# A change to a kernel

A Trainium2 kernel in Tile. Each change is traced through the code before it is run; then its result is given, and at the end why.

## The kernel

This version passes the check below. Parts that the changes do not touch are left out, as marked.

~~~python
from contextlib import ExitStack, contextmanager
from functools import partial
import numpy as np
import concourse.bass as bass
import concourse.tile as tile
from concourse import mybir
from concourse._compat import with_exitstack
from concourse.masks import make_identity
F32 = mybir.dt.float32
I32 = mybir.dt.int32
AF = mybir.ActivationFunctionType
ALU = mybir.AluOpType
AX = mybir.AxisListType
PSUM = bass.MemoryType.PSUM
P = 128
S = 512
D = 256
S2 = 64
NT = S // P
KC = D // P
NEG = -1.0e30
LN_EPS = 1e-5
PE = mybir.EngineType.PE
ALL = {PE, mybir.EngineType.Activation, mybir.EngineType.DVE, mybir.EngineType.Pool}
SLOT = 2048
TILES = 2
def _pipeline(units, stages, later=None, pieces=1):
    units = list(units)
    stages = [s if isinstance(s, tuple) else (k, s) for k, s in enumerate(stages)]
    for step in range(len(units) + max(k for k, _ in stages)):
        for k, stage in stages:
            if 0 <= step - k < len(units):
                stage(*units[step - k])
        for _ in range(pieces):
            if later:
                later.pop(0)()
    while later:
        later.pop(0)()
@with_exitstack
def decoder_kernel(ctx: ExitStack, tc: tile.TileContext, a: dict, out: bass.AP):
    nc = tc.nc
    NB = a["x"].shape[0]
    NE = a["mo_w1"].shape[0]
    REGION = NB * S
    ETILES = REGION // P
    DOUBLES, SINGLES = 2 * REGION // (TILES * P), NE - 1
    EARLY = 2 * (REGION - S) // (TILES * P) - (NE - 1)
    ROW = D + NE + 1
    pe, act, dve, pool, sp = nc.tensor, nc.scalar, nc.vector, nc.gpsimd, nc.sync
    const = ctx.enter_context(tc.tile_pool(name="const", bufs=1))
    ring = ctx.enter_context(tc.tile_pool(name="ring", bufs=8))
    work = ctx.enter_context(tc.tile_pool(name="work", bufs=2))
    pp = {}
    @contextmanager
    def psum(name, s, t, o):
        pool_of = partial(tc.tile_pool, space=PSUM, reuse_waits="tile")
        with (
            pool_of(name=f"ps_s{name}", bufs=s) as pp["s"],
            pool_of(name=f"ps_t{name}", bufs=t) as pp["t"],
            pool_of(name=f"ps_o{name}", bufs=o) as pp["o"],
        ):
            pp["one"] = o == 1
            yield
    def phase(name):
        return tc.tile_pool(name=name, bufs=2, side="right", reuse_waits="tile")
    def slot(name):
        return ring.tile([P, SLOT], F32, tag="slot", name=name)
    def s_tile(name):
        return pp["s"].tile([P, 2, 512], F32, tag="s", name=name)
    def t_tile(name):
        return pp["t"].tile([P, 4, P], F32, tag="t", name=name)
    def o_tile(name):
        return pp["o"].tile([P, 512], F32, tag="o", name=name)
    def u_tile(name):
        return t_tile(name).rearrange("p i n -> p (i n)") if pp["one"] else o_tile(name)
    n_evac = [0]
    def evac(dst, src):
        n_evac[0] += 1
        if n_evac[0] % 2:
            dve.tensor_copy(dst, src)
        else:
            act.copy(dst, src)
    ident = const.tile([P, P], F32, name="ident")
    make_identity(nc, ident)
    mhalf = const.tile([P, NT], F32, name="mhalf")
    pool.memset(mhalf, -0.5)
    one = const.tile([1, 1], F32, name="one")
    pool.memset(one, 1.0)
    row16 = const.tile([P, 4], F32, name="row16")
# ... lines 90 to 93 left out
    aug = const.tile([P, 1], F32, name="aug")
    dve.tensor_reduce(aug, row16, AX.X, ALU.add)
    noaug = const.tile([P, 1], F32, name="noaug")
    dve.tensor_scalar(noaug, aug, -1.0, 1.0, ALU.mult, ALU.add)
    xs = [const.tile([P, NT, D], F32, name=f"x{b}") for b in range(NB)]
    def load_x(b):
        sp.dma_start(out=xs[b], in_=a["x"][b].rearrange("(i p) d -> p i d", p=P))
    load_x(0)
    def rows(w):
        return w.rearrange("(c p) n -> p c n", p=P)
# ... lines 104 to 113 left out
    wo0 = const.tile([P, KC, D], F32, name="wo0")
# ... lines 115 to 130 left out
    wup = slot("wup").rearrange("p (c n) -> p c n", c=KC)
# ... lines 132 to 134 left out
    upb = const.tile([P, 8], F32, name="upb")
    sp.dma_start(out=upb, in_=a["ff_upb"].rearrange("(c p) -> p c", p=P))
    dnb = const.tile([P, D], F32, name="dnb")
    dnb2 = work.tile([P, D], F32, tag="r", name="dnb2", bufs=1)
# ... lines 139 to 141 left out
    bo1 = const.tile([P, D], F32, name="bo1")
    sp.dma_start(out=bo1, in_=a["xa_bo"].partition_broadcast(P))
    ctxT = const.tile([P, KC, NB * S2], F32, name="ctxT")
    sp.dma_start(out=ctxT, in_=rows(a["ctxT"]))
    small = const.tile([P, 16], F32, name="small")
    sp.dma_start(out=small, in_=a["small"])
    hmask, rev = small[:, 0:8], small[:, 8:16]
    def transposed(dst, src, width=D):
        for c in range(width // P):
            t = t_tile("tT")
            for i in range(NT):
                pe.transpose(t[:, i, :], src[:, i, c * P : (c + 1) * P], ident)
            evac(dst[:, c, :], t.rearrange("p i n -> p (i n)"))
    def x_transposed(b):
        xT = work.tile([P, KC, S], F32, tag="xT", name="xT")
        transposed(xT, xs[b])
        return xT
    def normed(dst, r, on_act=False, then=None):
        st = work.tile([P, NT, 6], F32, tag="st", name="st")
        mv = work.tile([P, NT, 2], F32, tag="mv", name="mv")
        ve = work.tile([P, NT], F32, tag="ve", name="ve")
        rs = work.tile([P, NT], F32, tag="rs", name="rs")
        for i in range(NT):
            dve.bn_stats(st[:, i, :], r[:, i, :])
            dve.bn_aggr(mv[:, i, :], st[:, i, :])
        dve.tensor_scalar(ve, mv[:, :, 1], LN_EPS, None, ALU.add)
        pool.tensor_tensor(rs, ve, mhalf, ALU.pow)
        def scaling(held=lambda instruction: instruction):
            if on_act:
                dve.scalar_tensor_tensor(ve, mv[:, :, 0], -1.0, rs, ALU.mult, ALU.mult)
            for i in range(NT):
                if on_act:
                    held(
                        act.activation(dst[:, i, :], r[:, i, :], AF.Identity, bias=ve[:, i : i + 1], scale=rs[:, i : i + 1])
                    )
                    continue
                dve.tensor_scalar(
                    dst[:, i, :], r[:, i, :], mv[:, i, 0:1], rs[:, i : i + 1], ALU.subtract, ALU.mult
                )
        if then is None:
            scaling()
        else:
            then.append(scaling)
    def r_tile():
        return work.tile([P, NT, D], F32, tag="r", name="r", bufs=1)
    def project_and_norm(b, lhs, w, n, plus, later=None):
        r = r_tile()
        def piece(i2):
# ... lines 190 to 208 left out
    def p_tile(n=S, bufs=3):
        return ph.tile([P, 2, n], F32, tag="p", name="p", bufs=bufs)
    def pt_tile(bufs=2):
        return ph.tile([P, 2, NT, P], F32, tag="pt", name="pt", bufs=bufs)
    def col(name, n):
        return work.tile([P, n], F32, tag=name, name=name, bufs=4)
    def masked_softmax(s, p, m, n, scale, sums, at):
        nm = col("nm", 2)
        for j in range(2):
# ... lines 218 to 232 left out
    def probs_transposed(p, pt, n):
        for j in range(2):
            t = t_tile("tP")
            for k in range(n):
                pe.transpose(t[:, k, :], p[:, j, k * P : (k + 1) * P], ident)
            evac(pt[j], t[:, 0:n, :])
    def butterfly_ops(bfly, bias_row, ahead=4):
        def in_turn(*operands):
            tc.keep_in_program_order(pool.tensor_tensor(*operands))
        def coef(name, k, at, rows_):
            w = bfly.tile([P, 512], F32, tag="coef", name="coef", bufs=ahead + 1)
            sp.dma_start(out=w[0:rows_], in_=a[name][k, at].partition_broadcast(rows_))
            return w
        def stage(name, k, ys, cross):
# ... lines 247 to 249 left out
            for y, rows_, n in ys:
                v = y.rearrange("p c (k two s) -> p c k two s", two=2, s=stride)
                va, vb = [[v[:, c, :, j, :] for c in range(n)] for j in range(2)]
                def temp(name):
                    t = bfly.tile([P, KC, 512], F32, tag=name, name=name, bufs=1)
                    return [t[0:rows_, c].rearrange("p (k s) -> p k s", s=stride) for c in range(n)]
                def scaled_by(dst, src, w, rows_=rows_):
                    in_turn(dst, src, w[0:rows_].rearrange("p (k s) -> p k s", s=stride), ALU.mult)
# ... lines 258 to 264 left out
        def stages():
            row = bias_row.unsqueeze(1)
            for k in range(10):
                yield from stage("ff_upw", k, ((wup, P, KC), (row, 1, 1)), (1, 2))
            for k in reversed(range(10)):
                yield from stage("ff_dnw", k, ((wdnT, P, KC),), (2, 1))
        waiting, coefs, last = [], 0, None
        for fetch, run, mult in stages():
            waiting.append((fetch and fetch(), run, mult))
            coefs += fetch is not None
            while coefs == ahead:
                w, run, mult = waiting.pop(0)
                if w is not None:
                    last, coefs = w, coefs - 1
                run(*([last] if mult else []))
                yield
        for w, run, mult in waiting:
            last = w if w is not None else last
            run(*([last] if mult else []))
            yield
    live = {}
    def qk_tiles():
        q = ph.tile([P, S], F32, tag="q", name="q")
        k = ph.tile([P, S], F32, tag="k", name="k")
        return q, k
    def l0_prepare(b):
        def turn(c):
            if c == 0:
                live["xT", b] = work.tile([P, KC, S], F32, tag="xT", name="xT")
            t = t_tile("tT")
            for i in range(NT):
                pe.transpose(t[:, i, :], xs[b][:, i, c * P : (c + 1) * P], ident)
            act.copy(live["xT", b][:, c, :], t.rearrange("p i n -> p (i n)"))
        def latent():
            xT = live["xT", b]
            latT = work.tile([P, S], F32, tag="lat", name="lat")
            o = t_tile("o_lat").rearrange("p i n -> p (i n)")
            for k in range(KC):
                pe.matmul(o[0:64, :], lhsT=wlat[:, k, :], rhs=xT[:, k, :], start=(k == 0), stop=(k == KC - 1))
            act.copy(latT[0:64, :], o[0:64, :])
            live["lat", b] = latT
# ... lines 306 to 322 left out
    def l0_project(b, g):
        xT, latT = live["xT", b], live["lat", b]
        q, k = qk_tiles()
        s = s_tile("s_qk")
        for c in range(KC):
            pe.matmul(s[:, 0, :], lhsT=wq0[:, c, g * P : (g + 1) * P], rhs=xT[:, c, :], start=(c == 0), stop=(c == KC - 1))
        pe.matmul(s[:, 1, :], lhsT=wupk[:, g * P : (g + 1) * P], rhs=latT[0:64, :], start=True, stop=True)
        act.copy(q, s[:, 0, :])
        act.activation(k, s[:, 1, :], AF.Identity, bias=aug)
        live["qk", b, g] = q, k
        live["mx", b, g] = col("mx", 16).rearrange("p (i j) -> p i j", i=NT)
        live["diag", b, g] = diags[g % 2]
# ... lines 335 to 367 left out
    def l0_shift(b, g):
# ... lines 369 to 377 left out
        made = []
        for name, x, tab in (("kr", k, rise), ("kf", k, fall), ("qf", q, fall), ("qr", q, rise)):
            t = ph.tile([P, S], F32, tag=name, name=name)
# ... lines 381 to 383 left out
    def l0_probs(b, g, kt):
# ... lines 385 to 398 left out
        for s in s2:
            pt = ph.tile([P, 2, S], F32, tag="pt", name="pt", bufs=3)
# ... lines 401 to 403 left out
    def l0_values(b, g, kt):
# ... lines 405 to 417 left out
        if kt == NT - 1:
            oT = ph.tile([P, S], F32, tag="oT", name="oT", bufs=1)
# ... lines 420 to 422 left out
    def l0_finish(b, g):
        if g == 0:
            live["att", b] = work.tile([P, NT, D], F32, tag="att", name="att")
        oT, att = live.pop(("oT", b, g)), live["att", b]
# ... lines 427 to 432 left out
        dve.tensor_tensor(
            att[:, :, g * 64 : (g + 1) * 64].rearrange("p i (h n) -> p i h n", h=4),
            t[:, :, :, 0:16],
            rsum.unsqueeze(3).to_broadcast([P, NT, 4, 16]),
            ALU.mult,
        )
    def l0_output(b):
        made = {}
        def turn(c):
            if c == 0:
                if b == NB - 1:
                    made["aT"] = work.tile([P, KC, S], F32, tag="xT", name="aT")
                else:
                    made["aT"] = ph.tile([P, KC, S], F32, tag="aT", name="aT", bufs=1)
            aT = made["aT"]
            t = t_tile("tT")
            for i in range(NT):
                pe.transpose(t[:, i, :], live["att", b][:, i, c * P : (c + 1) * P], ident)
            act.copy(aT[:, c, :], t.rearrange("p i n -> p (i n)"))
        def product(i2):
            if i2 == 0:
                made["r"] = r_tile()
            aT, r = made["aT"], made["r"]
            o = t_tile("o_out").rearrange("p (j i) n -> p j (i n)", j=2)
            for j in range(2):
                i = 2 * i2 + j
                for c in range(KC):
                    pe.matmul(
                        o[:, j, :], lhsT=aT[:, c, i * P : (i + 1) * P], rhs=wo0[:, c, :], start=(c == 0), stop=(c == KC - 1)
                    )
            dve.tensor_tensor(r[:, 2 * i2 : 2 * i2 + 2, :], o, xs[b][:, 2 * i2 : 2 * i2 + 2, :], ALU.add)
            if i2 == 1:
                normed(xs[b], r, on_act=True, then=None if b == NB - 1 else scalings)
        return [partial(turn, 0), partial(turn, 1), partial(product, 0), partial(product, 1)]
    with tc.tile_pool(name="bfly", bufs=1, side="right") as bfly, phase("l0_self") as ph, psum("a", 3, 1, 1):
        vaug = [ph.tile([P, NT, 288], F32, name=f"vaug{n}", bufs=1) for n in range(2)]
        mneg = ph.tile([P, NT, P], F32, name="mneg", bufs=1)
        pool.memset(mneg, 0.0)
        for n in range(2):
            pool.memset(vaug[n], 1.0)
        scored = slot("scored").rearrange("p (h n) -> p h n", h=4)
        diags = [slot(f"diag{i}").rearrange("p (i h n) -> p i h n", i=NT, h=4) for i in range(2)]
        bias_row = bfly.tile([1, 1024], F32, name="bias_row")
        sp.dma_start(out=bias_row, in_=a["ff_bexp"].rearrange("(o n) -> o n", o=1))
        butterfly = butterfly_ops(bfly, bias_row)
        units = [(b, g) for b in range(NB) for g in range(4)]
        later, scalings = [], []
        with tc.manual_schedule(engines={PE}):
            turn0, turn1, latent, values = l0_prepare(0)
            turn0()
            turn1()
            dve.tensor_tensor(wkT, wkT, wvT, ALU.add)
            o = o_tile("o_wlat")
            for c in range(KC):
                for k in range(KC):
# ... lines 488 to 493 left out
                    )
            act.copy(wlat.rearrange("p c n -> p (c n)"), o[:, 0 : KC * 64])
            latent()
            l0_project(*units[0])
# ... lines 498 to 539 left out
        for piece in later:
            piece()
        for scaling in scalings:
            scaling()
        unfinished = l0_output(NB - 1)
        for _ in butterfly:
            pass
        o = o_tile("o_bias")
        for f in range(8):
            pe.matmul(o[:, f : f + 1], lhsT=bias_row[0:1, f * P : (f + 1) * P], rhs=one, start=True, stop=True)
        dve.tensor_tensor(upb, o[:, 0:8], upb, ALU.add)
    ctx.enter_context(psum("b", 2, 3, 1))
    wqT = slot("wqT").rearrange("p (c n) -> p c n", c=KC)
# ... lines 553 to 559 left out
    def weights_of_layer_1():
        sp.dma_start(out=wqT, in_=rows(a["at_wqT"]))
        sp.dma_start(out=wkdT, in_=rows(a["at_wkdT"]))
        sp.dma_start(out=wkuT, in_=a["at_wkuT"])
        sp.dma_start(out=wvuT, in_=a["at_wvuT"])
        sp.dma_start(out=cs[:, 0, :], in_=a["rope"][0])
        for h in range(0, P, 32):
            sp.dma_start(out=cs[h : h + 32, 1, :], in_=a["rope"][1][h ^ 32 : (h ^ 32) + 32, :])
        sp.dma_start(out=causal, in_=a["causal"])
    def nothing(*_):
        pass
    def turned_x(b):
        xT = work.tile([P, KC, S], F32, tag="xT", name="xT")
        for c in range(KC):
            t = t_tile("tT")
            for i in range(NT):
                pe.transpose(t[:, i, :], xs[b][:, i, c * P : (c + 1) * P], ident)
            act.copy(xT[:, c, :], t.rearrange("p i n -> p (i n)"))
        return xT
    def l0x_keys(b):
        bd = ph.tile([P, KC, 8, S2], F32, tag="bd", name="bd")
        for c in range(KC):
            pool.tensor_tensor(
                bd[:, c],
                ctxT[:, c, b * S2 : (b + 1) * S2].unsqueeze(1).to_broadcast([P, 8, S2]),
                hmask.unsqueeze(2).to_broadcast([P, 8, S2]),
                ALU.mult,
            )
        mi = ph.tile([P, NT, S2], I32, tag="mi", name="mi")
        sp.dma_start(out=mi, in_=a["mask"][b].rearrange("(i p) k -> p i k", p=P))
        bias = ph.tile([P, NT, S2], F32, tag="bias", name="bias")
        dve.tensor_scalar(bias, mi, 1.0, 4.0e9, ALU.subtract, ALU.mult)
        live["bd", b], live["bias", b] = bd, bias
    def l0x_scores(b, i):
        xT, bd, bias = live["xT", b], live["bd", b], live["bias", b]
        if i == 0:
            live["sums", b] = ph.tile([P, NT, 16], F32, tag="sums", name="sums")
        ss = [s_tile("s_xs") for _ in range(2)]
        for c in range(KC):
            for r in range(4):
                quarter = slice(32 * r, 32 * r + 32)
                pe.matmul(
                    ss[r // 2][:, r % 2, c * P : (c + 1) * P],
                    lhsT=xT[quarter, c, i * P : (i + 1) * P],
                    rhs=bd[quarter, c, 2 * r : 2 * r + 2].rearrange("p h k -> p (h k)"),
                    start=True,
                    stop=True,
                )
        p = ph.tile([P, 16, S2], F32, tag="p", name="p")
        mx = col("mx16", 16)
        for j, s in enumerate(ss):
            dve.tensor_tensor(
                p[:, 8 * j : 8 * j + 8].rearrange("p (r h) k -> p r h k", r=2),
                s[:, :, 0 : 2 * P].rearrange("p r (h k) -> p r h k", k=S2),
                bias[:, i, :].unsqueeze(1).unsqueeze(1).to_broadcast([P, 2, 4, S2]),
                ALU.add,
            )
        dve.tensor_reduce(mx, p, AX.X, ALU.max)
        pool.tensor_tensor(p, p, mx.unsqueeze(2).to_broadcast([P, 16, S2]), ALU.subtract)
        live["p", b, i] = p
    def l0x_exps(b, i):
        act.activation(live["p", b, i], live["p", b, i], AF.Exp, scale=0.25)
    def l0x_sums(b, i):
        dve.tensor_reduce(live["sums", b][:, i, :], live["p", b, i], AX.X, ALU.add)
    def l0x_transposes(b, i):
        pf = live.pop(("p", b, i)).rearrange("p h k -> p (h k)")
        if i == 0:
            live["pt", b] = ph.tile([P, 8, S], F32, tag="pt", name="pt", bufs=1)
        pt = live["pt", b]
        for c in range(2):
            t = t_tile("tP")
            for h in range(4):
                pe.transpose(t[:, h, :], pf[:, (4 * c + h) * P : (4 * c + h + 1) * P], ident)
            act.copy(pt[:, 4 * c : 4 * c + 4, i * P : (i + 1) * P], t)
    def l0x_values(b):
        pt = live.pop(("pt", b))
        s = s_tile("s_xpv")
        for c in range(KC):
            for r in range(4):
                pe.matmul(
                    s[32 * r : 32 * r + 32, c, :],
                    lhsT=v2[b % 2][:, 4 * c + r, :],
                    rhs=pt[:, 2 * r + c, :],
                    start=True,
                    stop=True,
                )
        oT = ph.tile([P, KC, S], F32, tag="oT", name="oT", bufs=1)
        for c in range(KC):
            act.copy(oT[:, c, :], s[:, c, :])
        live["oT", b] = oT
        if b + 2 < NB:
            l0x_context(b + 2)
    def l0x_context(b):
        for j in range(2):
            sp.dma_start(
                out=v2[b % 2][64 * j : 64 * (j + 1), :, 16 * j : 16 * (j + 1)],
                in_=a["ctx"][b * S2 : (b + 1) * S2, :].rearrange("k (h two n) -> k h two n", two=2, n=16)[:, :, j, :],
            )
    def l0x_back(b):
        oT, sums = live.pop(("oT", b)), live.pop(("sums", b))
        rsum = ph.tile([P, NT, 16], F32, tag="rsum16", name="rsum16")
        for i in range(NT):
            dve.reciprocal(
                rsum[:, i, :].rearrange("p (c r e) -> p c r e", c=KC, r=4),
                sums[:, i, :].rearrange("p (r c e) -> p c r e", c=KC, r=4),
            )
        rx = ph.tile([P, NT, D], F32, tag="rx", name="rx", bufs=1)
        for i2 in range(2):
            t = t_tile("tO")
            for j in range(2):
                i = 2 * i2 + j
                for c in range(KC):
                    pe.transpose(t[:, 2 * j + c, :], oT[:, c, i * P : (i + 1) * P], ident)
            two = slice(2 * i2, 2 * i2 + 2)
            dve.tensor_tensor(
                rx[:, two, :].rearrange("p i (h n) -> p (i h) n", n=16),
                t.rearrange("p i (h n) -> p (i h) n", n=16),
                rsum[:, two, :].rearrange("p i h -> p (i h)").unsqueeze(2).to_broadcast([P, 32, 16]),
                ALU.mult,
            )
            pool.tensor_tensor(rx[:, two, :], rx[:, two, :], xs[b][:, two, :], ALU.add)
        normed(xs[b], rx, on_act=True, then=backs)
    ups, downs, backs, ends = [], [], [], []
    def ffn(b):
        xT = turned_x(b)
        gs = gates[b % 2]
        made = {}
        xb = work.tile([P, NT, D], F32, tag="att", name="xb")
        pool.tensor_tensor(xb, xs[b], dnb.unsqueeze(1).to_broadcast([P, NT, D]), ALU.add)
        def up(f2):
            s = s_tile("s_h")
            for j in range(2):
                f = 2 * f2 + j
                for c in range(KC):
                    pe.matmul(
                        s[:, j, :],
                        lhsT=wup[:, c, f * P : (f + 1) * P],
                        rhs=xT[:, c, :],
                        start=(c == 0),
                        stop=(c == KC - 1),
                    )
            for j in range(2):
                f = 2 * f2 + j
                act.activation(gs[f], s[:, j, :], AF.Gelu, bias=upb[:, f : f + 1])
        def down(n):
            if n == 0:
                made["r"] = r_tile()
            r = made["r"]
            i, half = n // 2, n % 2
            i2, j = i // 2, i % 2
            if j == 0 and half == 0:
                made["o"] = (t_tile("o_out").rearrange("p i n -> p (i n)") if i2 else o_tile("o_out")).rearrange(
                    "p (i n) -> p i n", i=2
                )
            for f in range(4 * half, 4 * half + 4):
                pe.matmul(
                    made["o"][:, j, :],
                    lhsT=gs[f][:, i * P : (i + 1) * P],
                    rhs=wdn[:, f, :],
                    start=(f == 0),
                    stop=(f == 7),
                )
            if j == 0 or half == 0:
                return
            two = slice(2 * i2, 2 * i2 + 2)
            dve.tensor_tensor(r[:, two, :], made["o"], xb[:, two, :], ALU.add)
            if i2 == 1:
                normed(xs[b], r, on_act=True, then=ends)
        ups.extend(partial(up, f2) for f2 in range(4))
        waiting.append([partial(down, n) for n in range(2 * NT)])
    waiting = []
    with phase("l0_context_ffn") as ph, tc.manual_schedule(engines=ALL):
        v2 = [ph.tile([P, 8, 32], F32, name=f"v2{n}", bufs=1) for n in range(2)]
        for n in range(2):
            pool.memset(v2[n], 0.0)
            l0x_context(n)
        l0x_keys(0)
        live["xT", 0] = turned_x(0)
        more = [slot(f"gate{n}") for n in range(2)]
        few = ph.tile([P, 8, S], F32, name="few", bufs=1)
        gates = [
            [few[:, f, :] for f in range(8)],
            [more[f // 4][:, f % 4 * S : (f % 4 + 1) * S] for f in range(8)],
        ]
        weights_of_layer_1()
        wdn = ph.tile([P, 8, D], F32, tag="wdn", name="wdn", bufs=1)
        def wdn_piece(f):
            t = t_tile("tW")
            for j in range(4):
                pe.transpose(t[:, j, :], wdnT[:, j % 2, (f + j // 2) * P : (f + j // 2 + 1) * P], ident)
            act.copy(wdn[:, f : f + 2, :].rearrange("p f n -> p (f n)"), t.rearrange("p j n -> p (j n)"))
        steps_ = [(b, i) for b in range(NB) for i in range(NT)]
        early = unfinished + [partial(wdn_piece, f) for f in range(0, 8, 2)]
        def one(queue):
            if queue:
                queue.pop(0)()
            elif early:
                early.pop(0)()
        def scale(queue):
            if queue:
                queue.pop(0)()
        for n in range(len(steps_) + 3):
            b, i = n // NT, n % NT
            first = n == NT
            if n < len(steps_):
                l0x_scores(b, i)
            if 0 < n <= len(steps_):
                l0x_sums(*steps_[n - 1])
            if i == 3 and waiting and (len(waiting) > 1 or not ups):
                downs.extend(waiting.pop(0))
            one(downs)
            if 0 < n <= len(steps_):
                l0x_transposes(*steps_[n - 1])
            if i == 1 and b > 1:
                l0x_back(b - 1)
            one(ups)
            if i == 2 and b > 1 or n == NT + 1:
                scale(backs)
            if i == 3:
                scale(ends)
            if n < len(steps_):
                l0x_exps(b, i)
            if i == 0 and b:
                l0x_values(b - 1)
            if first:
                l0x_back(0)
            if i == 2 and b + 1 < NB:
                live["xT", b + 1] = turned_x(b + 1)
            if downs:
                downs.pop(0)()
            if i == 0 and b + 1 < NB:
                l0x_keys(b + 1)
            if i == 2 and b > 1 or n == NT + 1:
                ffn(b - 1)
        while ups or downs or waiting:
            if ups:
                ups.pop(0)()
            if not downs and waiting and (len(waiting) > 1 or not ups):
                downs.extend(waiting.pop(0))
            for _ in range(2):
                if downs:
                    downs.pop(0)()
            scale(ends)
        scale(ends)
    turned = slot("turned").rearrange("p (two j n) -> p two j n", two=2, j=2)
    woT1 = slot("woT1").rearrange("p (c n) -> p c n", c=8)
    sp.dma_start(out=woT1, in_=rows(a["at_woT"]))
    def big_tile(name, bufs=1):
        return ph.tile([P, 8, S], F32, tag="big", name=name, bufs=bufs)
    dram = ctx.enter_context(tc.tile_pool(name="dram", bufs=1, space=bass.MemoryType.DRAM))
    rows_in = dram.tile([NE * REGION, ROW], F32, name="rows_in")
    total = dram.tile([NB * S + P, D], F32, name="total")
    keep = ctx.enter_context(tc.tile_pool(name="routing", bufs=1))
    inumbers = keep.tile([P, NB * NT + NE], I32, name="inumbers")
    numbers = keep.tile([P, NB * NT + NE], F32, name="numbers")
    tokens_at = keep.tile([P, NB * NT + 1], F32, name="tokens_at")
    pool.iota(inumbers[:, 0 : NB * NT + 1], pattern=[[P, NB * NT + 1]], base=0, channel_multiplier=1)
    dve.tensor_copy(tokens_at, inumbers[:, 0 : NB * NT + 1])
    zero = keep.tile([P, ROW], F32, name="zero")
    pool.memset(zero, 0.0)
    dve.tensor_copy(zero[:, D + NE : D + NE + 1], tokens_at[:, NB * NT : NB * NT + 1])
    fills = rows_in.rearrange("(n r p) d -> n p r d", p=P, r=NT)
    for n in range(NE * REGION // (NT * P)):
        sp.dma_start(out=fills[n], in_=zero.unsqueeze(1).to_broadcast([P, NT, ROW]))
    def l1_prepare(b, c):
        cols = slice(c * P, (c + 1) * P)
        def turn():
            live["xT", b] = x_transposed(b)
        def latent():
            xT = live["xT", b]
            latT = work.tile([P, S], F32, tag="lat", name="lat")
            o = u_tile("o_lat")
            for k in range(KC):
                pe.matmul(o, lhsT=wkdT[:, k, :], rhs=xT[:, k, :], start=(k == 0), stop=(k == KC - 1))
            evac(latT, o)
            live["lat", b] = latT
        def q_and_k():
# ... lines 837 to 841 left out
            qk = ph.tile([P, 2, S], F32, tag="qk", name="qk", bufs=3)
# ... lines 843 to 849 left out
        def v():
            latT = live["lat", b]
            t = t_tile("t_v")
            for j in range(NT):
                pe.matmul(t[:, j, :], lhsT=latT[:, j * P : (j + 1) * P], rhs=wvuT[:, cols], start=True, stop=True)
            v = ph.tile([P, NT, P], F32, tag="vc", name="vc", bufs=3)
            act.copy(v, t)
            qk = live.pop(("qk", b, c))
            live["qkv", b, c] = qk[:, 0, :], qk[:, 1, :], v
# ... lines 859 to 861 left out
    GROUPS = ((0, 1), (2,), (3,))
    def scaled(p, sums, n):
        rsum = col("rsum", 4)
        dve.reciprocal(rsum[:, 0:2], sums[:, 0:2])
        for j in range(2):
            dve.tensor_scalar(p[:, j, 0:n], p[:, j, 0:n], rsum[:, j : j + 1], None, ALU.mult)
    put_off = []
    def l1_scores(b, c, m):
        q, k, _ = live["qkv", b, c]
        s = s_tile("s_sc")
        width = sum(i + 1 for i in GROUPS[m]) * P
        p = ph.tile([P, 2, width], F32, tag=f"p{m}", name="p")
        sums = col("sums", 4)
        at = 0
# ... lines 876 to 887 left out
        at = 0
# ... lines 889 to 896 left out
    def l1_blocks(m):
        ats = [sum(j + 1 for j in GROUPS[m] if j < i) for i in GROUPS[m]]
        return [
            [(i, at + k) for i, at in zip(GROUPS[m], ats) if k <= i] for k in range(GROUPS[m][-1] + 1)
        ]
    def l1_transposes(b, c, m):
        p = live.pop(("p", b, c, m))
        pt = pt_tile(bufs=3)
        order = [at for block in l1_blocks(m) for _, at in block]
        for j in range(2):
            t = t_tile("tP")
            for n, at in enumerate(order):
                pe.transpose(t[:, n, :], p[:, j, at * P : (at + 1) * P], ident)
            act.copy(pt[:, j, 0 : len(order), :], t[:, 0 : len(order), :])
        live["pt", b, c, m] = pt
    def out_done(b, c, o, w, n, plus, then=None):
        if c == 0:
            live["aT", b] = big_tile("aT")
        aT = live["aT", b]
        evac(aT[:, c, :], o)
        if c == n - 1:
            project_and_norm(b, aT, w, n, plus(), put_off)
            if then:
                then(b)
    def l1_values(b, c):
        _, _, v = live.pop(("qkv", b, c))
# ... lines 923 to 938 left out
    BEHIND = (1, 2, 0)
# ... lines 940 to 942 left out
        for at in range(len(units) + 1):
# ... lines 944 to 981 left out
    HALF = (S + S2) // 2
# ... lines 983 to 995 left out
    def l1x_context_values(b):
        o = u_tile("o_v2")
        for kc in range(KC):
            pe.matmul(o, lhsT=ctxT[:, kc, b * S2 : (b + 2) * S2], rhs=wv2[:, kc, :], start=(kc == 0), stop=(kc == KC - 1))
        vx = [ph.tile([P, S], F32, tag=f"vx{n}", name="vx") for n in range(2)]
        evac(vx[0], o)
        for n in range(2):
            sp.dma_start(out=vx[1][S2 * n : S2 * (n + 1)], in_=vx[0][S2 * (1 - n) : S2 * (2 - n)])
        live["vx", b], live["vx", b + 1] = vx, vx[::-1]
    def l1x_share(b):
        live["xT", b] = x_transposed(b)
    def l1x_project(b, c, what):
        xT = live["xT", b]
        cols = slice(c * P, (c + 1) * P)
        if what == 0:
            q = ph.tile([P, S], F32, tag="q", name="q")
            live["qk", b, c] = q, ph.tile([P, S + 2 * S2], F32, tag="k", name="k")
# ... lines 1013 to 1034 left out
        v = ph.tile([P, NT, P], F32, tag="vc", name="vc", bufs=3)
        act.copy(v, t)
        live["qkv", b, c] = *live.pop(("qk", b, c)), v
    def l1x_ahead(b, c, i):
        nb, nc_ = (b, c + 1) if c < 3 else (b + 1, 0)
        if i != 1:
            if nb < NB:
                l1x_project(nb, nc_, {0: 0, 2: 1, 3: 2}[i])
        elif b + 1 < NB:
            if c == 1 and b % 2:
                l1x_context_values(b + 1)
            elif c == 2:
                l1x_share(b + 1)
    def l1x_scores(b, c, i):
        q, k, _ = live["qkv", b, c]
# ... lines 1050 to 1067 left out
    def l1x_transposes(b, c, i):
        p = live.pop(("p", b, c, i)).rearrange("p j n -> p (j n)")
        if i == 0:
            live["pt", b, c] = pts[c % 2], ph.tile([P, S], F32, tag="pt2", name="pt2")
# ... lines 1072 to 1080 left out
    def l1x_values(b, c, k):
# ... lines 1082 to 1085 left out
        _, _, v = live["qkv", b, c]
# ... lines 1087 to 1097 left out
        def plus():
            xb = work.tile([P, NT, D], F32, tag="att", name="xb")
            pool.tensor_tensor(xb, xs[b], bo1.unsqueeze(1).to_broadcast([P, NT, D]), ALU.add)
            return xb
        out_done(b, c, o, wo1, 4, plus, routed)
    gb = keep.tile([P, 2, KC], F32, name="gb")
    sp.dma_start(out=gb[:, 0, :], in_=a["mo_gamma"].rearrange("(c p) -> p c", p=P))
    sp.dma_start(out=gb[:, 1, :], in_=a["mo_beta"].rearrange("(c p) -> p c", p=P))
    rw = keep.tile([P, KC, NE], F32, name="rw")
    sp.dma_start(out=rw, in_=rows(a["mo_rwT"]))
    ones = keep.tile([P, P], F32, name="ones")
    under = keep.tile([P, P], F32, name="under")
# ... lines 1110 to 1113 left out
    steps = keep.tile([P, ETILES], F32, name="steps")
    region = keep.tile([P, NE], F32, name="region")
    count = keep.tile([P, NE], F32, name="count")
# ... lines 1117 to 1122 left out
    def e_tile(name):
        return work.tile([P, NT, NE], F32, tag=name, name=name, bufs=1)
    def e_col(name):
        return work.tile([P, NT], F32, tag=name, name=name, bufs=1)
    def over_e(c):
        return c.unsqueeze(2).to_broadcast([P, NT, NE])
    def over_i(c):
        return c.unsqueeze(1).to_broadcast([P, NT, NE])
    def route_norm(b):
        z = keep.tile([P, NT, ROW], F32, tag="zr", name="z")
        normed(z[:, :, 0:D], xs[b])
        dve.tensor_scalar(xs[b], xs[b], 2.0, None, ALU.mult)
        sp.dma_start(out=total[b * S : (b + 1) * S, :].rearrange("(i p) d -> p i d", p=P), in_=xs[b])
        live["z", b] = z
    def route_transposes(b):
        z = live["z", b]
        xnT = work.tile([P, KC, S], F32, tag="xT", name="xnT")
# ... lines 1140 to 1166 left out
        act.activation(pr, pr, AF.Exp, scale=1.0 / 1.5)
# ... lines 1168 to 1171 left out
    def greatest(pick, left):
        top, hit = e_col("top"), e_tile("hit")
        dve.tensor_reduce(top, left, AX.X, ALU.max)
        dve.tensor_tensor(hit, left, over_e(top), ALU.is_equal)
        dve.tensor_tensor(hit, hit, over_i(rev), ALU.mult)
        dve.tensor_reduce(top, hit, AX.X, ALU.max)
        dve.tensor_tensor(pick, over_i(rev), over_e(top), ALU.is_equal)
        return pick
    def route_picks(b):
# ... lines 1181 to 1185 left out
        picked = work.tile([P, NT + 1, NE], F32, tag="both", name="both", bufs=1)
        pool.memset(picked[:, NT, :], 0.0)
        both, z = picked[:, 0:NT, :], live["z", b]
# ... lines 1189 to 1192 left out
    def route_places(b):
        picks, picked = live.pop(("picks", b))
        o = u_tile("o_rank")
        tiles = picked.rearrange("p i e -> p (i e)")
# ... lines 1197 to 1205 left out
        for k in range(2):
            dve.tensor_tensor(hit, picks[k], rank, ALU.mult)
            dve.tensor_reduce(place, hit, AX.X, ALU.add)
            row = work.tile([P, NT], I32, tag=f"irow{k}", name="irow", bufs=2)
# ... lines 1210 to 1217 left out
    tables = ctx.enter_context(tc.tile_pool(name="tables", bufs=1))
    def e_vec(name):
        return tables.tile([P, NE], F32, name=name)
    def passed(dst, c, less, every, op):
        at = steps[:, 0 : ETILES : every]
        n = ETILES // every
        grid = tables.tile([P, NE, ETILES], F32, tag="grid", name="grid")[:, :, 0:n]
        dve.tensor_scalar(dst, c, -float(less), None, ALU.add)
        dve.tensor_tensor(grid, dst.unsqueeze(2).to_broadcast([P, NE, n]), at.unsqueeze(1).to_broadcast([P, NE, n]), op)
        dve.tensor_reduce(dst, grid, AX.X, ALU.add)
    def up_to(dst, n):
        t = tables.tile([P, NE, NE], F32, tag="cum", name="cum")
        dve.tensor_tensor(t, rev.unsqueeze(1).to_broadcast([P, NE, NE]), rev.unsqueeze(2).to_broadcast([P, NE, NE]), ALU.is_ge)
        dve.tensor_tensor(t, t, n.unsqueeze(1).to_broadcast([P, NE, NE]), ALU.mult)
        dve.tensor_reduce(dst, t, AX.X, ALU.add)
    def taken(dst, n, cum, limit):
        dve.tensor_tensor(dst, cum, n, ALU.subtract)
        dve.tensor_scalar(dst, dst, float(limit), None, ALU.min)
        dve.scalar_tensor_tensor(dst, cum, float(limit), dst, ALU.min, ALU.subtract)
    def look_up(e, tile_, mine, n, count_of, cum, first, size):
        spread = [P, n, NE]
        off = tables.tile([P, NE], F32, tag="off", name="off")
# ... lines 1240 to 1244 left out
        past = tables.tile([P, EARLY, NE], F32, tag="past", name="past")[:, 0:n]
# ... lines 1246 to 1254 left out
        none = tables.tile([P, EARLY], F32, tag="none", name="none")[:, 0:n]
        dve.tensor_scalar(none, e, NE - 0.5, float(NE * ETILES - TILES), ALU.is_gt, ALU.mult)
        dve.tensor_tensor(tile_, tile_, none, ALU.max)
    def whole_numbers(tab, name):
        dve.tensor_scalar(tab[:, 0, :], tab[:, 0, :], float(NE - 1), None, ALU.min)
        itab = tables.tile([1, 2, tab.shape[2]], I32, name=name)
        dve.tensor_copy(itab, tab[0:1])
        return itab
    tables_rows = ctx.enter_context(tc.tile_pool(name="rows", bufs=1))
    used = e_vec("used")
    mine1 = tables.tile([P, EARLY, NE], F32, name="mine1")
    LATE = DOUBLES - EARLY
    mine2 = tables.tile([P, LATE + SINGLES + 1, NE], F32, name="mine2")
    where = {}
    def early_blocks():
        full, cum = e_vec("full"), e_vec("cum1")
        passed(full, count, TILES * P, TILES, ALU.is_ge)
        up_to(cum, full)
        tab = tables.tile([P, 2, EARLY], F32, name="tab1")
        look_up(tab[:, 0, :], tab[:, 1, :], mine1, EARLY, full, cum, None, TILES)
        taken(used, full, cum, EARLY)
        itab = whole_numbers(tab, "itab1")
        for n in range(EARLY):
            where[n] = itab[:, :, n], mine1[:, n, :], TILES
    def late_blocks():
        tiles, pairs, cum, more = e_vec("tiles"), e_vec("pairs"), e_vec("cum2"), e_vec("more")
        n = LATE + SINGLES + 1
        tab = tables.tile([P, 2, n], F32, name="tab2")
# ... lines 1283 to 1304 left out
    def moe_load(n, into):
        at, _, size = where[n]
        cells = tables.tile([1, 2], I32, tag="cells", name="cells", bufs=8)
# ... lines 1308 to 1312 left out
        xr = into.tile([P, TILES, ROW], F32, tag="xr", name="xr")[:, 0:size]
# ... lines 1314 to 1317 left out
    def moe_pre(n):
        size = where[n][2]
        xr = live["load", n][0]
        xnT = ph.tile([P, KC, TILES * P], F32, tag="xnT", name="xnT")[:, :, 0 : size * P]
# ... lines 1322 to 1333 left out
    def moe_up(n):
        size = where[n][2]
        _, w1, _, _ = live["load", n]
        xnT = live.pop(("xnT", n))
        h = ph.tile([P, 8, TILES * P], F32, tag="h", name="h").rearrange("p f n -> p (f n)")[:, 0 : 8 * size * P]
# ... lines 1339 to 1341 left out
            s = s_tile("s_h").rearrange("p j (k n) -> p (j k) n", n=size * P)
# ... lines 1343 to 1354 left out
    def moe_down(n):
        _, mine, size = where[n]
        h = live.pop(("h", n))
        xr, _, w2, cells = live.pop(("load", n))
# ... lines 1359 to 1368 left out
        wt = ph.tile([P, TILES, NE], F32, tag="wt", name="wt", bufs=2)[:, 0:size]
        share = ph.tile([P, TILES], F32, tag="share", name="share", bufs=2)[:, 0:size]
        to = ph.tile([P, TILES], I32, tag="to", name="to", bufs=4)[:, 0:size]
# ... lines 1372 to 1376 left out
        y = ph.tile([P, TILES, D], F32, tag="y", name="y", bufs=3)
# ... lines 1378 to 1388 left out
    AHEAD = 1
    def routed(b):
        pieces = [partial(f, b) for f in (route_norm, route_transposes, route_odds, route_picks, route_places)]
        if b == NB - 1:
            last_route.extend(pieces[:1] + 2 * [nothing] + pieces[1:])
            return
        product = put_off.pop()
        put_off.extend([lambda: (product(), pieces[0]()), nothing] + pieces[1:])
        if b == NB - 2:
            put_off.append(early_blocks)
            put_off.extend(partial(moe_load, n, tables_rows) for n in range(AHEAD))
# ... lines 1400 to 1409 left out
    ph = ctx.enter_context(phase("l1_experts"))
    last_route.append(late_blocks)
    xrows = ctx.enter_context(tc.tile_pool(name="xrows", bufs=5, side="right"))
# ... lines 1413 to 1420 left out
    for b in range(NB):
        y = ph.tile([P, NT, D], F32, tag="y_out", name="y_out", bufs=4)
        normed(y, halves[b], on_act=True)
        act.dma_start(out=out[b].rearrange("(p i) d -> p i d", p=P), in_=y)
def _shape_constants():
# ... lines 1426 to 1433 left out
    rope = np.stack([np.tile(cos.T, (2, 1)), np.tile(sin.T, (2, 1))])
# ... lines 1435 to 1441 left out
def _padded_heads(w):
    w = w.reshape(w.shape[0], -1, 16)
    return np.pad(w, ((0, 0), (0, 0), (0, 16))).reshape(w.shape[0], -1)
# ... lines 1445 to 1447 left out
    def maps(w):
        return w.transpose(0, 2, 3, 1).reshape(10, 4, 512)
# ... lines 1450 to 1489 left out
def kernel(**inputs):
# ... lines 1491 to 1494 left out
    for name, v in _arrays(inputs).items():
        arrays[f"in_{name}"] = v
        args[name] = nc.dram_tensor(f"in_{name}", v.shape, mybir.dt.from_np(v.dtype), kind="ExternalInput").ap()
    out = nc.dram_tensor("out_0", arrays["in_x"].shape, F32, kind="ExternalOutput").ap()
# ... lines 1499 to 1503 left out
~~~

## The check

Each version is built for the chip and then run in the instruction-level simulator with its race detector on. The run must end, and the outputs must be finite and agree with the reference within bounds. A version can fail by a data race, a semaphore race, a deadlock, NaN or inf, wrong values, a read of memory that it has not written, or a refusal by the build. The simulator fills memory that was never written with NaN and refuses most reads of bytes that still belong to an earlier tile. Tile gives a tile its slot at its first write; tiles of one tag take their slots in the order in which the code first writes them, while other ready work may be reordered; a deadlock over slots is found when the kernel is built.

## Change 1, to the kernel above

~~~diff
--- before.py
+++ after.py
@@ -462,7 +462,7 @@
                     )
             dve.tensor_tensor(r[:, 2 * i2 : 2 * i2 + 2, :], o, xs[b][:, 2 * i2 : 2 * i2 + 2, :], ALU.add)
             if i2 == 1:
-                normed(xs[b], r, on_act=True, then=None if b == NB - 1 else scalings)
+                normed(xs[b], r, on_act=True, then=ends if b == NB - 1 else scalings)
         return [partial(turn, 0), partial(turn, 1), partial(product, 0), partial(product, 1)]
     with tc.tile_pool(name="bfly", bufs=1, side="right") as bfly, phase("l0_self") as ph, psum("a", 3, 1, 1):
         vaug = [ph.tile([P, NT, 288], F32, name=f"vaug{n}", bufs=1) for n in range(2)]
@@ -568,8 +568,9 @@
         sp.dma_start(out=causal, in_=a["causal"])
     def nothing(*_):
         pass
-    def turned_x(b):
-        xT = work.tile([P, KC, S], F32, tag="xT", name="xT")
+    def turned_x(b, xT=None):
+        if xT is None:
+            xT = work.tile([P, KC, S], F32, tag="xT", name="xT")
         for c in range(KC):
             t = t_tile("tT")
             for i in range(NT):
@@ -605,7 +606,7 @@
                     start=True,
                     stop=True,
                 )
-        p = ph.tile([P, 16, S2], F32, tag="p", name="p")
+        p = ph.tile([P, 16, S2], F32, tag="p", name="p", bufs=4)
         mx = col("mx16", 16)
         for j, s in enumerate(ss):
             dve.tensor_tensor(
@@ -677,34 +678,30 @@
                 rsum[:, two, :].rearrange("p i h -> p (i h)").unsqueeze(2).to_broadcast([P, 32, 16]),
                 ALU.mult,
             )
-            pool.tensor_tensor(rx[:, two, :], rx[:, two, :], xs[b][:, two, :], ALU.add)
+            (pool if b else dve).tensor_tensor(rx[:, two, :], rx[:, two, :], xs[b][:, two, :], ALU.add)
         normed(xs[b], rx, on_act=True, then=backs)
-    ups, downs, backs, ends = [], [], [], []
+    pieces, backs, ends, pluses = [], [], [], []
     def ffn(b):
-        xT = turned_x(b)
-        gs = gates[b % 2]
+        xT = turned_x(b, ph.tile([P, KC, S], F32, tag="xF", name="xF", bufs=1))
         made = {}
-        xb = work.tile([P, NT, D], F32, tag="att", name="xb")
-        pool.tensor_tensor(xb, xs[b], dnb.unsqueeze(1).to_broadcast([P, NT, D]), ALU.add)
-        def up(f2):
-            s = s_tile("s_h")
-            for j in range(2):
-                f = 2 * f2 + j
-                for c in range(KC):
-                    pe.matmul(
-                        s[:, j, :],
-                        lhsT=wup[:, c, f * P : (f + 1) * P],
-                        rhs=xT[:, c, :],
-                        start=(c == 0),
-                        stop=(c == KC - 1),
-                    )
-            for j in range(2):
-                f = 2 * f2 + j
-                act.activation(gs[f], s[:, j, :], AF.Gelu, bias=upb[:, f : f + 1])
+        def up(f):
+            s = o_tile("s_h") if f % 2 else t_tile("s_h").rearrange("p i n -> p (i n)")
+            for c in range(KC):
+                pe.matmul(
+                    s,
+                    lhsT=wup[:, c, f * P : (f + 1) * P],
+                    rhs=xT[:, c, :],
+                    start=(c == 0),
+                    stop=(c == KC - 1),
+                )
+            act.activation(gates[f], s, AF.Gelu, bias=upb[:, f : f + 1])
+        def plus():
+            made["xb"] = work.tile([P, NT, D], F32, tag="att", name="xb")
+            pool.tensor_tensor(made["xb"], xs[b], dnb.unsqueeze(1).to_broadcast([P, NT, D]), ALU.add)
         def down(n):
             if n == 0:
                 made["r"] = r_tile()
-            r = made["r"]
+            xb, r = made["xb"], made["r"]
             i, half = n // 2, n % 2
             i2, j = i // 2, i % 2
             if j == 0 and half == 0:
@@ -714,7 +711,7 @@
             for f in range(4 * half, 4 * half + 4):
                 pe.matmul(
                     made["o"][:, j, :],
-                    lhsT=gs[f][:, i * P : (i + 1) * P],
+                    lhsT=gates[f][:, i * P : (i + 1) * P],
                     rhs=wdn[:, f, :],
                     start=(f == 0),
                     stop=(f == 7),
@@ -725,9 +722,9 @@
             dve.tensor_tensor(r[:, two, :], made["o"], xb[:, two, :], ALU.add)
             if i2 == 1:
                 normed(xs[b], r, on_act=True, then=ends)
-        ups.extend(partial(up, f2) for f2 in range(4))
-        waiting.append([partial(down, n) for n in range(2 * NT)])
-    waiting = []
+        pluses.append(plus)
+        pieces.extend(partial(up, f) for f in range(8))
+        pieces.extend(partial(down, n) for n in range(2 * NT))
     with phase("l0_context_ffn") as ph, tc.manual_schedule(engines=ALL):
         v2 = [ph.tile([P, 8, 32], F32, name=f"v2{n}", bufs=1) for n in range(2)]
         for n in range(2):
@@ -736,11 +733,7 @@
         l0x_keys(0)
         live["xT", 0] = turned_x(0)
         more = [slot(f"gate{n}") for n in range(2)]
-        few = ph.tile([P, 8, S], F32, name="few", bufs=1)
-        gates = [
-            [few[:, f, :] for f in range(8)],
-            [more[f // 4][:, f % 4 * S : (f % 4 + 1) * S] for f in range(8)],
-        ]
+        gates = [more[f // 4][:, f % 4 * S : (f % 4 + 1) * S] for f in range(8)]
         weights_of_layer_1()
         wdn = ph.tile([P, 8, D], F32, tag="wdn", name="wdn", bufs=1)
         def wdn_piece(f):
@@ -749,58 +742,69 @@
                 pe.transpose(t[:, j, :], wdnT[:, j % 2, (f + j // 2) * P : (f + j // 2 + 1) * P], ident)
             act.copy(wdn[:, f : f + 2, :].rearrange("p f n -> p (f n)"), t.rearrange("p j n -> p (j n)"))
         steps_ = [(b, i) for b in range(NB) for i in range(NT)]
-        early = unfinished + [partial(wdn_piece, f) for f in range(0, 8, 2)]
-        def one(queue):
+        turn0, turn1, product0, product1 = unfinished
+        def some(n):
+            for _ in range(n):
+                if pieces:
+                    pieces.pop(0)()
+        def run(queue):
             if queue:
                 queue.pop(0)()
-            elif early:
-                early.pop(0)()
-        def scale(queue):
-            if queue:
-                queue.pop(0)()
-        for n in range(len(steps_) + 3):
+        for n, aside in enumerate((None, turn0, turn1, product0)):
+            l0x_scores(*steps_[n])
+            if aside is not None:
+                aside()
+            l0x_exps(*steps_[n])
+        for n in range(NT):
+            l0x_sums(*steps_[n])
+            l0x_transposes(*steps_[n])
+        l0x_keys(1)
+        live["xT", 1] = turned_x(1)
+        l0x_values(0)
+        for f in range(0, 8, 2):
+            wdn_piece(f)
+        l0x_scores(*steps_[NT])
+        l0x_back(0)
+        product1()
+        l0x_exps(*steps_[NT])
+        run(backs)
+        ffn(0)
+        run(pluses)
+        for n in range(NT + 1, len(steps_) + 3):
             b, i = n // NT, n % NT
-            first = n == NT
+            early = b == 1 or n == 2 * NT
+            if i == 2 and b > 1:
+                run(backs)
             if n < len(steps_):
                 l0x_scores(b, i)
-            if 0 < n <= len(steps_):
+            if n <= len(steps_):
                 l0x_sums(*steps_[n - 1])
-            if i == 3 and waiting and (len(waiting) > 1 or not ups):
-                downs.extend(waiting.pop(0))
-            one(downs)
-            if 0 < n <= len(steps_):
                 l0x_transposes(*steps_[n - 1])
+            if i == 1:
+                run(ends)
             if i == 1 and b > 1:
                 l0x_back(b - 1)
-            one(ups)
-            if i == 2 and b > 1 or n == NT + 1:
-                scale(backs)
-            if i == 3:
-                scale(ends)
+            some(2)
+            if i == 0:
+                l0x_values(b - 1)
             if n < len(steps_):
                 l0x_exps(b, i)
-            if i == 0 and b:
-                l0x_values(b - 1)
-            if first:
-                l0x_back(0)
             if i == 2 and b + 1 < NB:
                 live["xT", b + 1] = turned_x(b + 1)
-            if downs:
-                downs.pop(0)()
+            some(1 if early else 2)
             if i == 0 and b + 1 < NB:
                 l0x_keys(b + 1)
-            if i == 2 and b > 1 or n == NT + 1:
+            elif i == 1 and b == 1:
+                l0x_keys(b + 1)
+            if i == 3:
+                run(pluses)
+            if i == 2 and b > 1:
                 ffn(b - 1)
-        while ups or downs or waiting:
-            if ups:
-                ups.pop(0)()
-            if not downs and waiting and (len(waiting) > 1 or not ups):
-                downs.extend(waiting.pop(0))
-            for _ in range(2):
-                if downs:
-                    downs.pop(0)()
-            scale(ends)
-        scale(ends)
+        run(pluses)
+        run(ends)
+        while pieces:
+            run(pieces)
+        run(ends)
     turned = slot("turned").rearrange("p (two j n) -> p two j n", two=2, j=2)
     woT1 = slot("woT1").rearrange("p (c n) -> p c n", c=8)
     sp.dma_start(out=woT1, in_=rows(a["at_woT"]))
~~~

### Trace

1. The diff by hunk.
 - `l0_output`: the last batch's `normed` appends to `ends` instead of running its scaling at once. Tags `r`, `mv`, `ve`, `rs`.
 - `turned_x`: optional destination tile.
 - `l0x_scores`: tag `p` goes from 2 to 4 slots.
 - `l0x_back`: the residual add moves to `dve` for b=0. Lists become `pieces, backs, ends, pluses`.
 - `ffn`: `xF` tile (one slot), one PSUM bank per `up(f)` from `o` or `t`, `xb` made in `plus`, one gate set.
 - `down`: reads `made["xb"]` and `gates[f]`.
 - Setup: `few` removed, `gates` from two ring slots.
 - Driver: a printed prelude for steps 0 to 4, then a loop from n=5, then a tail.

2. Value of NB. `y_out` has `bufs=4` for one tile per batch, and `if b + 2 < NB: l0x_context(b + 2)` needs more than two batches. NB=4 fits, which gives 16 steps and a loop over n=5..18. The shape source is left out. With NB=2, the unguarded `elif i == 1 and b == 1: l0x_keys(b + 1)` would index past the data; the printed hints speak for 4.

3. Names. Is `ends` bound when `l0_output(NB - 1)` needs it? `unfinished` holds only partials; `product1()` runs after `pieces, backs, ends, pluses = ...`. Smaller b evaluates `scalings`. `routed` has its own `pieces`, and `run` in `butterfly_ops` is local and exhausted. Left-out lines could still name `ups` or `downs`, but nothing printed does.

4. Tag `xT` (two slots). First writes: xT0, aT (in `turn0`), xT1, xT2, xT3.
 - xT1 needs a slot while aT is held until `product1`. xT0's last reads are in `l0x_scores(0,3)`, issued before `turned_x(1)`, so xT0's slot serves.
 - xT2 at n=6 takes aT's slot, last read in the prelude.
 - xT3 at n=10 follows the last read of xT1 in scores(1,3) at n=7.
 The FFN no longer draws on this tag. No cycle here.

5. Order of `pieces` by hand. `ffn(0)` queues ups 0-7 and downs 0-7.
 - n=5: up0, up1, up2. n=6: up3-5. n=7: up6, up7, down0. n=8 (`early`): down1-3. n=9: four, down4-7. Sixteen in all, empty before `ffn(1)` at n=10.
 - `ffn(1)`: n=11 up0-3, n=12 up4-7, n=13 down0-3, n=14 down4-7, then `ffn(2)`.
 - `ffn(2)`: n=15 to 18 likewise, then `ffn(3)` and the tail.
 Could one gate set be overwritten early? The first up of the next batch (n=11, n=15, tail) always follows down7 of the previous one. `xF` is rewritten at n=10, 14 and 18, after the last ups at n=7, 12 and 16.

6. Is `made["xb"]` set before `down(0)`? The plus of b=0 runs in the prelude; down0 is n=7. The plus of b=1 runs at n=11, down0 at n=13. b=2: n=15 against n=17. b=3: `run(pluses)` in the tail before `while pieces`. Each key exists. Each plus also follows `run(backs)` for that batch (prelude, n=10, 14, 18), so it reads normalised `xs[b]`. Tag `att` has two slots: att(3) ends at `turn1`, and each xb ends with its batch's downs.

7. Tag `r` (one slot), the place most exposed to a slot deadlock, since scaling is deferred.
 - The r from `product0` is held until its scaling; `run(ends)` at n=5 pops it, and the next r is down0 at n=7.
 - The r of ffn(0) gets its `normed` at n=9, after that step's `run(ends)`. It stays held until n=13, where `run(ends)` stands before `some(2)` issues down0 of ffn(1).
 - ffn(1): normed at n=14, popped at n=17 before down0 of ffn(2).
 - ffn(2): normed at n=18, popped by the tail's `run(ends)` before ffn(3)'s down0. The final `run(ends)` takes ffn(3).
 Every release precedes its claimant in program order.

8. Tags `mv`, `ve`, `rs` (two slots). Prelude: back(0), then product1, so two are held; `run(backs)` frees one and n=5 the other. n=9: back(1) plus ffn(0); backs pops at n=10, ends at n=13 ahead of back(2). n=14: backs pops back(2) before down7 normalises. n=17: ends pops before back(3). n=18: backs pops first. Never three.

9. Is `xs[3]` used before its deferred scaling at n=5? `turned_x(3)` runs at n=10, `turned_x(2)` at n=6 does not touch it, and the prelude turns only xs[0] and xs[1], completed in the earlier phase. No stale read.

10. Attention tiles. Four `p` tiles live over prelude steps 0-3 fit `bufs=4`; p(1,0) follows the transposes. `pt` (one slot): values(0) precedes transposes(1,0) at n=5; values(1) at n=8 precedes transposes(2,0) at n=9. `oT`: values(b) before back(b), which precedes the next values. `sums`: sums(2) starts at n=8 with sums(0) gone since back(0). `bd` and `bias`: keys(1) in the prelude precedes scores(1,0); keys(2) at n=5 follows scores(0,3); keys(3) at n=8 follows scores(1,3). `rx`: back(1) at n=9 is long after `run(backs)`, popped again at n=10.

11. PSUM. The pools are 2x2 + 3 + 1 = 8 banks. `up(f)` fills 512 fp32, one bank, which satisfies the one-bank matmul limit in the Trainium skill's PSUM page. Does an odd `up` ask for the single `o` slot while `down` holds it? The o tile is held from down0 to down3, and the ups of that batch are all done while those of the next come later. down4-7 hold one `t` of three within one loop step; between them come no other `t` tiles at n=9, 14 or 18. In `made["o"]` the j=0 group ends at f=7 in down1, before j=1's `start` clears the bank's bits in down2, so no open sum is lost.

12. Weights and ring. All four `wdn_piece` calls come before down0, covering f 0..7 of `wdn`. Both gate slots existed before; their first writes still follow `weights_of_layer_1()` and precede `turned`. Ring lines 553-559 are left out.

13. Space and operands. `few` frees 16384 bytes; `xF` adds 4096 and `p` 8192, so the phase shrinks by 4096 bytes. The `dve` add for b=0 has SBUF fp32 operands, all starting at partition 0, so the different-quadrant hang on the skill's VectorE page does not arise.

14. Weighing. No fault was found in the printed lines. The riskiest new access is the write of `r` in down0 at n=13 while ffn(0)'s scaling is pending; `if i == 1: run(ends)` before `some(2)` closes it. What remains open is the left-out code and NB. The forecast is that the version passes.

Verdict before the run: it passes the check (chance of passing: 87 in 100).

### Result

The version passed the check. It also gave the right result on a Trainium2 chip.

## Why change 1 passed

A near version deadlocked:

~~~text
DeadlockException: Deadlock detected!
Tile both_20262 (needed by I-20263, InstMemset from kernel.py::1190) is waiting for a slot of tag 'both' (without tag= or offset=, a tile's tag is its name) of pool 'work' (bufs=1); all of that tag's slots are held by both_19433.
Tile r_8104 (needed by I-8123, InstTensorTensor from kernel.py::722) is waiting for a slot of tag 'r' (without tag= or offset=, a tile's tag is its name) of pool 'work' (bufs=1); all of that tag's slots are held by r_7811.
Tile tT_8174 (needed by I-8175, InstMatmult from kernel.py::577) is waiting for a slot of tag 't' of pool 'ps_tb' (bufs=3); all of that tag's slots are held by o_out_8163, tP_8151, tP_8157.
[cut]
~~~

From that version to this one:

~~~diff
--- before.py
+++ after.py
@@ -781,4 +781,6 @@
                 l0x_sums(*steps_[n - 1])
                 l0x_transposes(*steps_[n - 1])
+            if i == 1:
+                run(ends)
             if i == 1 and b > 1:
                 l0x_back(b - 1)
@@ -791,6 +793,4 @@
                 live["xT", b + 1] = turned_x(b + 1)
             some(1 if early else 2)
-            if i == 1:
-                run(ends)
             if i == 0 and b + 1 < NB:
                 l0x_keys(b + 1)
@@ -802,4 +802,5 @@
                 ffn(b - 1)
         run(pluses)
+        run(ends)
         while pieces:
             run(pieces)
~~~

The easiest place to break is tag `r`, with `bufs=1`. `down(7)` calls `normed(..., then=ends)`, so the `r` tile stays held until a later `run(ends)` issues its scaling. The next batch's first write of `r` is the `dve.tensor_tensor(r[:, two, :], ...)` in `down(3)`. PE, Activation, DVE and Pool are all under `manual_schedule`, and that scaling begins with a `dve.scalar_tensor_tensor`. If it is issued after the write, it queues on DVE behind an instruction that waits for the slot it would free.

Here `run(ends)` at `i == 1` precedes both `some` calls. At n=13 it releases ffn(0)'s tile, and at n=17 ffn(1)'s. The tail's first `run(ends)` releases ffn(NB-2)'s tile before the last batch's downs.

In the near version it stood after both `some` calls. At n=9 that released ffn(0) at once, but ffn(1)'s scaling, appended at n=14, was still pending when `down(3)` of ffn(2) ran at n=17. The message says that r_8104, needed by I-8123 (InstTensorTensor), waits while r_7811 holds the slot. That the holder is ffn(1)'s is likely, from counting the ids. The `t` and `both` waits follow from it. The rule comes from the message and the stated slot behaviour. The near version's missing tail call was not reached separately (not run alone).

The trace in hindsight. Step 7 decided it: each release precedes its claimant.

Step 2, "NB=4 fits", is a guess and false. In the near run tT_8174 follows o_out_8163 by 8 matmuls, one exp and the xT tile, which is the driver's `turned_x(b + 1)` at n=18, so likely NB is at least 6. The range "n=5..18" and the tail placements in steps 5 to 7 fall with it, though the pattern repeats.

Step 9 takes xs[3] as last; it is xs[NB-1]. Likewise the att(3) of step 6 is the tile of batch NB-1.

Step 11, "no other `t` tiles at n=9, 14 or 18", is false: `turned_x` sits between down5 and down6 at 14 and 18. One slot is held and two rotate.

Step 14, "the write of `r` in down0", is false: down3 writes first. Step 7 makes the same slip when it names down0 as the claimant: `r_tile()` is called there, but the slot is claimed in down3, for ffn(0) at n=8. Its order of release and claim still holds.

The pass settles the left-out ring lines.

To carry over. When a tile's last reads are deferred into a queue under a manual schedule, check for each batch, the tail included, that the queue is drained before the next tile of that one-slot tag is first written.
